# A change to a kernel

A Trainium2 kernel in Tile. Each change is traced through the code before it is run; then its result is given, and at the end why.

## The inputs

The reference program's inputs, by name, type and shape:

~~~text
x: float32 [128, 32, 256]
ctx_1024: float32 [128, 257, 256]
L0_xattn_Wq: float32 [256, 256]
L0_xattn_bq: float32 [256]
L0_xattn_Wk: float32 [256, 256]
L0_xattn_bk: float32 [256]
L0_xattn_Wv: float32 [256, 256]
L0_xattn_bv: float32 [256]
L0_attn_Wq: float32 [128, 256]
L0_attn_bq: float32 [128]
L0_attn_Wk: float32 [128, 256]
L0_attn_bk: float32 [128]
L0_attn_Wv: float32 [128, 256]
L0_attn_bv: float32 [128]
L0_attn_Wo: float32 [256, 128]
L0_attn_bo: float32 [256]
L0_ffn_w1: float32 [1024, 256]
L0_ffn_w2: float32 [256, 1024]
L1_xattn_wq: float32 [16, 16, 16]
L1_xattn_bq: float32 [16, 16]
L1_xattn_wk: float32 [16, 16, 16]
L1_xattn_bk: float32 [16, 16]
L1_xattn_wv: float32 [16, 16, 16]
L1_xattn_bv: float32 [16, 16]
L1_xattn_wo: float32 [256, 256]
L1_xattn_bo: float32 [256]
L1_attn_Wq: float32 [256, 256]
L1_attn_bq: float32 [256]
L1_attn_Wk: float32 [256, 256]
L1_attn_bk: float32 [256]
L1_attn_Wv: float32 [256, 256]
L1_attn_bv: float32 [256]
L1_ffn_router_w: float32 [8, 256]
L1_ffn_w1: float32 [8, 256, 1024]
L1_ffn_w2: float32 [8, 1024, 256]
~~~

## The kernel

This version passes the check below. Parts that the changes do not touch are left out, as marked.

~~~python
from contextlib import ExitStack
import concourse.bass as bass
import concourse.tile as tile
from concourse import mybir
from concourse._compat import with_exitstack
from concourse.masks import make_identity
F32 = mybir.dt.float32
BF16 = mybir.dt.bfloat16
I32 = mybir.dt.int32
AF = mybir.ActivationFunctionType
ALU = mybir.AluOpType
AX = mybir.AxisListType
PSUM = bass.MemoryType.PSUM
DRAM = bass.MemoryType.DRAM
P = 128
D = 256
S = 32
NB = 4
SK = 257
NKC = 2
LK = NKC * P
NH = 16
FF = 1024
E = 8
# ... lines 25 to 28 left out
MAGIC = 12582912.0
EPS = 1e-5
# ... lines 31 to 38 left out
def rounds_of_tiles(together):
    per, most, pairs = [], 0, 0
# ... lines 41 to 47 left out
class Slots:
    def __init__(self, items):
        self.free = [(0.0, i, t) for i, t in enumerate(items)]
        self.waiting = []
class Thread:
    def __init__(self, work, rank, at):
        self.work, self.rank, self.at = work, rank, at
        self.ask = None
        self.done = None
        self.waiting = []
class Order:
    LAG = {"PE": 300.0, "DVE": 130.0, "ACT": 150.0, "POOL": 90.0, "SP": 3500.0}
# ... lines 60 to 62 left out
    def __init__(self):
        self.until = dict.fromkeys(self.LAG, 0.0)
        self.idle = lambda ns: None
        self.recent = []
        self.array = 0.0
        self.ready = []
        self.table = None
        self.now = None
    def thread(self, work, rank, at=None):
        t = Thread(work, rank, self.now.at if at is None else at)
        outer, self.now = self.now, t
        self.go_on(t, None)
        self.now = outer
        return t
    def give(self, slots, item):
        at = self.now.at
        if slots.waiting:
            t = min(slots.waiting, key=lambda t: t.rank)
            slots.waiting.remove(t)
            t.at = max(t.at, at)
            outer, self.now = self.now, t
            self.go_on(t, item)
            self.now = outer
        else:
            slots.free.append((at, len(slots.free), item))
    def go_on(self, t, value):
        while True:
            try:
                ask = t.work.send(value)
            except StopIteration:
                t.done = t.at
                for w in t.waiting:
                    w.at = max(w.at, t.at)
                    outer, self.now = self.now, w
                    self.go_on(w, None)
                    self.now = outer
                return
            value = None
            if isinstance(ask, Slots):
                if not ask.free:
                    ask.waiting.append(t)
                    return
                best = min(ask.free, key=lambda f: f[:2])
                ask.free.remove(best)
                t.at = max(t.at, best[0])
# ... lines 108 to 114 stand in the diff
                t.at = max(t.at, ask.done)
            else:
                t.ask = ask
                self.ready.append(t)
                return
    def keep_busy(self, begin):
        at, since = self.until["PE"], begin - self.WINDOW
# ... lines 122 to 124 left out
        ns = self.idle(min(begin - at, self.SHARE * self.WINDOW - took))
        if ns:
            self.recent.append((at, at + ns, self.array - array))
            self.until["PE"] = at + ns
            self.filled = getattr(self, "filled", 0) + ns
    WINDOW = 3400.0
# ... lines 131 to 168 left out
def perceiver(ctx: ExitStack, tc: tile.TileContext, a: dict, out: bass.AP):
    nc = tc.nc
    n_tok = a["x"].shape[0]
    G = n_tok // P
    TOGETHER = routed_together(G)
    CAP = capacity(n_tok)
    REG = region(n_tok)
    ROUNDS = rounds_of_tiles(TOGETHER)
    NT = max(ROUNDS)
    DUMP = E * REG
    NOBODY = DUMP + P
    n_slots = NOBODY + P
    const = ctx.enter_context(tc.tile_pool(name="const", bufs=1))
    dram = ctx.enter_context(tc.tile_pool(name="dram", bufs=1, space=DRAM))
    small = ctx.enter_context(tc.tile_pool(name="small", bufs=6))
    x_rows = dram.tile([n_tok + P, D], F32, name="x_rows")
    slot_ids = dram.tile([n_slots, IDW], I32, name="slot_ids")
    def cload(name, shape, dtype=F32, eng=None):
        t = const.tile(shape, dtype, name=name)
        (eng or nc.sync).dma_start(t, a[name])
# ... lines 189 to 205 stand in the diff
    ident = const.tile([P, P], F32, name="ident")
    make_identity(nc, ident)
    identb = const.tile([P, P], BF16, name="identb")
    nc.vector.tensor_copy(identb, ident)
    ones = const.tile([P, P], F32, name="ones")
    nc.gpsimd.memset(ones, 1.0)
    mhalf = const.tile([P, 1], F32, name="mhalf")
    nc.gpsimd.memset(mhalf, -0.5)
    def keep_where(t, pattern, base, mult, fill, op=ALU.is_ge):
# ... lines 215 to 217 left out
    def blocks(t, size, fill):
        keep_where(t, [[-S, NB], [0, size]], 0, 1, fill)
        keep_where(t, [[S, NB], [0, size]], S - 1, -1, fill)
# ... lines 221 to 243 left out
    own2 = const.tile([P, 2], F32, name="own2")
    nc.vector.tensor_tensor(own2, own4[:, 0:2], own4[:, 2:4], ALU.add)
    to_own = const.tile([P, 2, 2, 2, 2, 16], F32, name="to_own")
    nc.gpsimd.memset(to_own, 0.0)
    for c in range(2):
        for i in range(2):
            for h in range(2):
                lo = (2 * c + h) * S
                nc.gpsimd.memset(to_own[lo : lo + S, i, c, i, h, :], 1.0)
    before = const.tile([P, P], F32, name="before")
# ... lines 254 to 263 left out
    logits = const.tile([P, G, E], F32, name="logits")
    counts = const.tile([P, 2, E], F32, name="counts")
    nc.vector.memset(counts, 0.0)
    done = const.tile([P, E], F32, name="done")
    nc.vector.memset(done, 0.0)
    w1q = const.tile([P, 2, FF], BF16, name="w1q")
    w2q = const.tile([P, 8, D], BF16, name="w2q")
    wscale = const.tile([P, 2], F32, name="wscale")
    fold0 = const.tile([P, 2, D], F32, name="fold0")
    fold0_b = const.tile([P, 2], F32, name="fold0_b")
    fold0_u = const.tile([P, 2], F32, name="fold0_u")
    fold0_c = const.tile([P, 1], F32, name="fold0_c")
    foldl = const.tile([P, 2, D], F32, name="foldl")
    foldl_b = const.tile([P, 2], F32, name="foldl_b")
    foldl_c = const.tile([P, 1], F32, name="foldl_c")
    fold1 = const.tile([P, 2, P], F32, name="fold1")
    fold1_b = const.tile([P, 2, 2], F32, name="fold1_b")
    fold1_u = const.tile([P, 2, 8], F32, name="fold1_u")
# ... lines 282 to 367 stand in the diff
    LANES = min(6, G)
    order = Order()
    def matmul(out, lhsT, rhs, **how):
        nc.tensor.matmul(out, lhsT=lhsT, rhs=rhs, **how)
        k, m = lhsT.shape[0], lhsT.shape[-1]
        n = 1
        for size in rhs.shape[1:]:
            n *= size
        order.array += k * m / (P * P) * n / 2.4 * (4 if rhs.dtype == F32 else 1)
    ps_s = Slots([[ps_keep.tile([P, 2 * LK], F32, name=f"sps{r}") for r in range(4)]])
    ps_g = Slots([ps_keep.tile([P, 512], F32, name=f"ps{i}") for i in range(4)])
    probs = Slots([keep.tile([P, 4 * LK], F32, name=f"probs{i}") for i in range(2)])
    tokens = Slots([keep.tile([P, D], F32, name=f"x{i}") for i in range(8)])
    halves_w = Slots([keep.tile([P, 2 * FF], F32, name=f"w{i}") for i in range(3)])
    in_turn = Slots([None])
    rows_in = Slots([keep.tile([P, D], F32, name=f"xt{i}") for i in range(3)])
    rows_mid = Slots(
# ... lines 385 to 391 left out
    class Parts:
        def __init__(self, name, n, of, size):
            self.all = keep.tile([P, of * size], F32, name=f"{name}{n}")
            self.parts = [self.all[:, i * size : (i + 1) * size] for i in range(of)]
            self.back = 0
# ... lines 397 to 434 left out
    class Lane:
        part = {
# ... lines 437 to 439 left out
        def __init__(self, i):
            self.i, self.made = i, {}
        def __call__(self, name, *shape):
            if name in self.part:
                of, lo, n = self.part[name]
                t = self(of, 2 * D)[:, lo : lo + n]
                return t if len(shape) == 1 else t.rearrange(self.dims[len(shape)], **dict(zip("abcd", shape)))
            if name not in self.made:
                self.made[name] = keep.tile([P, *shape], F32, name=f"{name}_{self.i}")
            return self.made[name]
    lanes = Slots([Lane(i) for i in range(LANES)])
    def idle(ns):
        n = int(ns // 220)
        free = [f for f in ps_s.free if f[0] <= order.until["PE"]]
        if n < 1 or not free:
# ... lines 455 to 461 stand in the diff
    def pe(ns, emit):
        return [("PE", ns, emit)]
    def dve(ns, emit):
        return [("DVE", ns, emit)]
# ... lines 466 to 469 left out
    def either(by_dve, by_pool, emit):
        return [("DVE", by_dve, lambda: emit(nc.vector)), ("POOL", by_pool, lambda: emit(nc.gpsimd))]
    def copy(out, in_, n):
        return [
            ("ACT", 60 + 0.815 * n, lambda: nc.scalar.copy(out, in_)),
            ("DVE", 67 + 1.035 * n, lambda: nc.vector.tensor_copy(out, in_)),
        ]
    def less_magic(out, in_, n):
        return [
            ("ACT", 60 + 0.845 * n, lambda: nc.scalar.activation(out, in_, AF.Copy, bias=-MAGIC)),
            ("DVE", 67 + 1.035 * n, lambda: nc.vector.tensor_scalar(out, in_, MAGIC, None, ALU.subtract)),
        ]
    def load_context(b, got):
        kT = yield from taken_from(keysT)
        yield [("SP", 450, lambda: nc.sync.dma_start(kT[0], a["ctxT"][b]), None, 0.0)]
        kn = yield from taken_from(keys)
        yield [("SP", 450, lambda: nc.sync.dma_start(kn[0], a["ctx"][b]), None, 0.0)]
        got.append((kT, kn))
    def layernorm(ln, xg):
        st, mv, rstd, xn = ln("st", 6), ln("mv", 2), ln("rstd", 1), ln("xn", D)
        def stats():
            nc.vector.bn_stats(st, xg)
            nc.vector.bn_aggr(mv, st)
        yield dve(552, stats)
        def root():
# ... lines 495 to 501 stand in the diff
        ps = yield ps_g
        pt = ps[:, 0:D].rearrange("p (c t) -> p c t", c=2)
        def turn():
            for c in range(2):
                nc.tensor.transpose(pt[:, c, :], x[:, c * P : (c + 1) * P], ident)
        yield pe(221, turn)
        yield copy(t, pt, D)
        order.give(ps_g, ps)
        return t
    def over_tokens(col, n):
        return col.unsqueeze(2).to_broadcast([P, n, P])
    def plus_columns(out, in_, col):
        def chunks():
            for c in range(2):
                nc.scalar.activation(out[:, c, :], in_[:, c, :], AF.Identity, bias=col[:, c : c + 1])
        return [
            ("ACT", 500, chunks),
            ("DVE", 335, lambda: nc.vector.tensor_tensor(out, in_, over_tokens(col, 2), ALU.add)),
# ... lines 520 to 522 left out
    def plus_row(xg, row):
        yield either(332, 740, lambda e: e.tensor_tensor(xg, xg, row, ALU.add))
    def products(out, pairs):
        for n, (lhsT, rhs) in enumerate(pairs):
            matmul(out, lhsT=lhsT, rhs=rhs, start=n == 0, stop=n == len(pairs) - 1)
    def folded_queries(xnT, ps, w):
        for oc in range(2):
            products(
                ps[:, oc * P : (oc + 1) * P],
                [(w[:, kc, oc * P : (oc + 1) * P], xnT[:, kc, :]) for kc in range(2)],
            )
    def over_keys(out, e, n, at=None):
        ps = at or (yield ps_g)
        by_key = ps[:, 0 : n * LK].rearrange("p (n c t) -> p n c t", n=n, c=NKC)
        def turn():
# ... lines 538 to 544 stand in the diff
    def cross_attention_0(g, ln, rank, loaded, kv):
        xg = ln.x
        xn = yield from layernorm(ln, xg)
        xb = order.thread(plus_row(xg, bv0), rank)
        xnT = yield from transposed(ln, xn, "xnT")
        qT, qb, nm, sums, ri = ln("qT", 2, P), ln("qb", 1), ln("nm", 1), ln("sums", 1), ln("ri", 1)
        ps = yield ps_g
        cps = ps[:, 256:257]
# ... lines 553 to 558 stand in the diff
        order.give(ps_g, ps)
        yield loaded
        sps = yield ps_g
        def scores():
            for c in range(2):
                for b in range(NB):
# ... lines 565 to 569 left out
        for kT, _ in kv[0:NB]:
            give_back(keysT, kT)
        def top():
            nc.vector.tensor_reduce(nm, sps[:, 0:SK], AX.X, ALU.max, negate=True)
            nc.vector.tensor_scalar(nm, nm, qb, qb, ALU.subtract, ALU.add)
        yield dve(645, top)
# ... lines 576 to 587 left out
        inverted = order.thread(one_step(dve(150, invert)), order.now.rank)
# ... lines 589 to 594 left out
        def average():
            for c in range(NKC):
                for b in range(NB):
# ... lines 598 to 602 left out
        order.give(probsT, pT)
        for _, kn in kv[0:NB]:
            give_back(keys, kn)
        av, last = ln("xn", D), kv[NB]
        yield dve(395, lambda: nc.vector.scalar_tensor_tensor(av, last, p_last, aps[:, 0:D], ALU.mult, ALU.add))
# ... lines 608 to 613 stand in the diff
        yield inverted
        yield dve(395, lambda: nc.vector.scalar_tensor_tensor(xg, ops[:, 0:D], ri, xg, ALU.mult, ALU.add))
        order.give(ps_g, ops)
    def masked_softmax(ln, sps, mask, scale, qb=None):
        sm, mx, nm, sums, ri = ln("sm", P), ln("mx", 1), ln("nm", 1), ln("sums", 1), ln("ri", 1)
        def top():
            nc.vector.tensor_tensor_reduce(
                out=sm, in0=sps[:, 0:P], in1=mask, scale=1.0, scalar=-3.0e38, op0=ALU.add, op1=ALU.max, accum_out=mx
            )
            if qb is None:
                nc.vector.tensor_scalar_mul(nm, mx, -scale)
            else:
                nc.vector.tensor_scalar(mx, mx, qb, None, ALU.add)
                nc.vector.scalar_tensor_tensor(nm, mx, -scale, qb, ALU.mult, ALU.add)
        yield dve(400 if qb is None else 560, top)
        order.give(ps_g, sps)
        yield act(
            400, lambda: nc.scalar.activation(sm, sm, AF.Exp, bias=nm, scale=scale, accum_out=sums), "exp"
        )
        inverted = order.thread(one_step(dve(75, lambda: nc.vector.reciprocal(ri, sums))), order.now.rank)
        ps = yield ps_g
        pT = ln("pTa", P)
        yield pe(110, lambda: nc.tensor.transpose(ps[:, 0:P], sm, ident))
        yield copy(pT, ps[:, 0:P], P)
        order.give(ps_g, ps)
        return pT, ri, inverted
# ... lines 640 to 645 stand in the diff
        ps = yield ps_g
        qkp = ps[:, 0:D].rearrange("p (c t) -> p c t", c=2)
        vps = ps[:, D : D + P]
        def project():
            for n, w in enumerate((wqa, wka)):
                products(qkp[:, n, :], [(w[:, kc, :], xnT[:, kc, :]) for kc in range(2)])
            products(vps, [(xnT[:, kc, :], wva[:, kc, :]) for kc in range(2)])
        yield pe(1335, project)
        yield plus_columns(qkT, qkp, cols[:, 12:14])
        yield dve(199, lambda: nc.vector.tensor_tensor(v[:, 0:P], vps, rows[:, 0, 0:P], ALU.add))
        order.give(ps_g, ps)
        sps = yield ps_g
        yield pe(221, lambda: products(sps[:, 0:P], [(qkT[:, 0, :], qkT[:, 1, :])]))
        pT, ri, inverted = yield from masked_softmax(ln, sps, causal, 128.0**-0.5)
        ops = yield ps_g
        yield pe(221, lambda: products(ops[:, 0:P], [(v[:, 0:P], pT)]))
        yield copy(oT, ops[:, 0:P], P)
        order.give(ps_g, ops)
        yps = yield ps_g
        yield pe(326, lambda: products(yps[:, 0:D], [(oT, woa)]))
        yield xb
        yield inverted
        yield dve(395, lambda: nc.vector.scalar_tensor_tensor(xg, yps[:, 0:D], ri, xg, ALU.mult, ALU.add))
        order.give(ps_g, yps)
    def rounded(ln, v, n):
        am, sc, worth = ln("am", 1), ln("sc", 1), ln(f"worth{n}", 1)
        def scale():
            nc.vector.tensor_reduce(am, v, AX.X, ALU.max, apply_absolute_value=True)
# ... lines 674 to 685 stand in the diff
        ps = yield ps_g
        pt = ps[:, 0:D].rearrange("p (c t) -> p c t", c=2)
        def turn():
            for c in range(2):
                nc.tensor.transpose(pt[:, c, :], xn[:, c * P : (c + 1) * P], ident)
        yield pe(221, turn)
        yield less_magic(xqT, pt, D)
        order.give(ps_g, ps)
        def half(f):
            hps = yield ps_g
            yield pe(
                440, lambda: products(hps, [(xqT[:, kc, :], w1q[:, kc, f * 512 : (f + 1) * 512]) for kc in range(2)])
            )
            yield act(
                590, lambda: nc.scalar.activation(h[:, f * 512 : (f + 1) * 512], hps, AF.Gelu, scale=worth), "gelu"
            )
            order.give(ps_g, hps)
        other = order.thread(half(1), order.now.rank)
        yield from half(0)
        yield other
        worth = yield from rounded(ln, h, 1)
        def quarter(n):
            ps = yield ps_g
            pt = ps.rearrange("p (c t) -> p c t", c=4)
            def turn():
                for c in range(4):
                    nc.tensor.transpose(pt[:, c, :], h[:, (4 * n + c) * P : (4 * n + c + 1) * P], ident)
            yield pe(388, turn)
            yield less_magic(hqT[:, 4 * n : 4 * n + 4, :], pt, 512)
            order.give(ps_g, ps)
        other = order.thread(quarter(1), order.now.rank)
# ... lines 717 to 719 left out
        yield pe(800, lambda: products(yps[:, 0:D], [(hqT[:, fc, :], w2q[:, fc, :]) for fc in range(8)]))
        order.give(ffn, buf)
        yield dve(395, lambda: nc.vector.scalar_tensor_tensor(xg, yps[:, 0:D], worth, xg, ALU.mult, ALU.add))
        order.give(ps_g, yps)
# ... lines 724 to 729 stand in the diff
        qb, last = qbl[:, 0], qbl[:, 1]
        ps = yield ps_g
        cps = ps[:, D : D + NH]
        def queries():
            for c in range(2):
                products(ps[:, c * P : (c + 1) * P], [(fold1[:, c, :], xnT[:, c, :])])
                products(cps[:, 8 * c : 8 * c + 8], [(xnT[:, c, :], fold1_u[:, c, :])])
        yield pe(888, queries)
        yield dve(85, lambda: nc.vector.tensor_tensor(qb_tok, cps, fold1_c, ALU.add))
        spread = ln("spread", 4, NB, 4)
        def moved():
            yield dve(
                137,
                lambda: nc.vector.tensor_tensor(
                    spread, qb_tok.rearrange("p (ch r) -> p ch r", ch=4).unsqueeze(2).to_broadcast([P, 4, NB, 4]),
                    own_b.unsqueeze(1).unsqueeze(3).to_broadcast([P, 4, NB, 4]), ALU.mult,
# ... lines 746 to 790 left out
        def pair(n):
# ... lines 792 to 794 left out
            for j, b in enumerate(bs):
                yield loaded[b]
                kT = kv[b][0][0]
                def scores():
                    for r in range(4):
                        for c in range(2):
                            matmul(
# ... lines 802 to 804 left out
                                start=True, stop=True, tile_position=(32 * r, 64 * c),
# ... lines 806 to 811 left out
            def top(s):
                for r in range(2 * s, 2 * s + 2):
                    nc.vector.tensor_reduce(nm[:, :, r], sps[r].rearrange("p (j k) -> p j k", j=2), AX.X, ALU.max)
                at = nm[:, :, 2 * s : 2 * s + 2]
                nc.vector.scalar_tensor_tensor(
# ... lines 817 to 823 stand in the diff
                    yield t
                if hf["avp"] is None:
                    def taken():
                        hf["avp"] = yield ps_g
                    if not hf["asked"]:
                        hf["asked"].append(order.thread(taken(), order.now.rank))
                    yield hf["asked"][0]
                avp = hf["avp"].rearrange("p (s b n) -> p s b n", s=2, b=NB)
                for j, b in enumerate(bs):
                    def products_of_keys():
                        for k in range(NKC):
                            for c in range(2):
                                for i in range(2):
                                    lo = 32 * (2 * c + i)
                                    matmul(
                                        avp[lo : lo + 32, s, b, :],
# ... lines 840 to 845 left out
            def half(s):
# ... lines 847 to 889 left out
        def over_top():
            nc.vector.tensor_tensor(nms, nms, qb, ALU.subtract)
            nc.vector.tensor_tensor(p_l, last, qb, ALU.add)
# ... lines 893 to 896 left out
        def inverse():
            nc.vector.tensor_tensor(sums, sums, by_r, ALU.add)
            nc.vector.reciprocal(ri[:, 0], sums)
# ... lines 900 to 902 left out
        rx = e[:, 0 : 4 * LK].rearrange("p (w n q) -> p w n q", w=2, q=S)
        for w in range(2):
            yield either(
                598, 1280,
                lambda e: e.tensor_tensor(
                    rx[:, w], ri[:, w].rearrange("p i s b -> p (i s b)").unsqueeze(2).to_broadcast([P, 16, S]),
                    same_q.unsqueeze(1).to_broadcast([P, 16, S]), ALU.mult,
                ),
# ... lines 911 to 929 stand in the diff
        yield dve(
            333,
            lambda: nc.vector.tensor_tensor(
                al.rearrange("p (n q) -> p n q", q=S), rps[:, D : 2 * D].rearrange("p (n q) -> p n q", q=S),
                last_v[:, g].rearrange("p s b -> p (s b)").unsqueeze(2).to_broadcast([P, 8, S]), ALU.mult,
            ),
        )
        order.give(ps_g, rps)
        yield either(332, 740, lambda e: e.tensor_tensor(aR, aR, al, ALU.add))
        ops = yield ps_g
        yield pe(757, lambda: products(ops[:, 0:D], [(aR[:, s * P : (s + 1) * P], wvo1[:, s, :]) for s in range(2)]))
        yield xb
        yield dve(335, lambda: nc.vector.tensor_tensor(xg, ops[:, 0:D], xg, ALU.add))
        order.give(ps_g, ops)
    def self_attention_1(g, ln):
# ... lines 945 to 950 stand in the diff
        yield plus_columns(qT, ps[:, 0:D].rearrange("p (c t) -> p c t", c=2), foldl_b)
        order.give(ps_g, ps)
        sps = yield ps_g
        yield pe(440, lambda: products(sps[:, 0:P], [(qT[:, oc, :], xnT[:, oc, :]) for oc in range(2)]))
        vps = yield ps_g
        yield pe(765, lambda: products(vps[:, 0 : D + 1], [(xnT[:, kc, :], wvl[:, kc, :]) for kc in range(2)]))
        def values():
            nc.vector.tensor_tensor(qb, vps[:, D : D + 1], foldl_c, ALU.add)
            nc.vector.tensor_tensor(v, vps[:, 0:D], rows[:, 2, :], ALU.add)
# ... lines 960 to 963 left out
        yield pe(326, lambda: products(ops[:, 0:D], [(pT, v)]))
        yield inverted
        yield dve(395, lambda: nc.vector.scalar_tensor_tensor(xg, ops[:, 0:D], ri, xg, ALU.mult, ALU.add))
        order.give(ps_g, ops)
    def router(g, ln):
        xg = ln.x
        sent = [order.thread(locked(at_out, "POOL", 1000, lambda: nc.gpsimd.dma_start(out[g * P : (g + 1) * P, :], xg)), order.now.rank)]
        xn = yield from layernorm(ln, xg)
# ... lines 972 to 975 left out
        ps = yield ps_g
# ... lines 977 to 992 left out
    def scatter(dst, idx, src, op=ALU.bypass):
# ... lines 994 to 1001 left out
    def route(r):
# ... lines 1003 to 1006 left out
        def made(name, *shape, dtype=F32):
# ... lines 1008 to 1048 left out
        ps = yield ps_g
        rps = ps[:, 0 : 4 * RB * E].rearrange("p (n k i e) -> p n k i e", n=2, k=2, i=RB)
# ... lines 1051 to 1056 left out
        rank = made("rank", 2, RB, E)
# ... lines 1058 to 1130 left out
    def tiles_of_round(r):
        n = ROUNDS[r]
        work, last = route_work, r == len(ROUNDS) - 1
# ... lines 1134 to 1141 left out
        over = lambda t: t.unsqueeze(1).to_broadcast(te)
        tiles = iota_t[:, 0:n].unsqueeze(2).to_broadcast(te)
        def there():
            two = work.tile([P, 2, E], F32, name="t_two")
            nc.vector.tensor_scalar_min(two, counts, float(CAP))
            nc.vector.tensor_tensor(full, two[:, 0, :], two[:, 1, :], ALU.add)
            nc.vector.tensor_scalar(full, full, 1.0 / TS, (1 if last else -1) * (TS - 1) / (2.0 * TS), ALU.mult, ALU.add)
            nc.vector.tensor_scalar(full, full, MAGIC, MAGIC, ALU.add, ALU.subtract)
            nc.vector.tensor_tensor(full, full, done, ALU.subtract)
# ... lines 1151 to 1178 left out
        order.now.made = i_row, i_exp
# ... lines 1180 to 1187 left out
    def expert_tile(r, t, i_row, i_exp):
        after = sum(TOGETHER[: r + 1]) + 0 + (t + 0) // 2
# ... lines 1190 to 1193 left out
        w1, w2 = [], []
# ... lines 1195 to 1215 left out
        mid = yield rows_mid
        ps = yield ps_g
        pt = ps[:, 0:D].rearrange("p (c t) -> p c t", c=2)
        def turn():
# ... lines 1220 to 1228 left out
        wk = w1[0].rearrange("p (kc f) -> p kc f", kc=2)
        for half in range(2):
# ... lines 1231 to 1242 left out
        order.give(halves_w, w1[0])
        yield landed[1]
        wf = w2[0].rearrange("p (fc d) -> p fc d", fc=8)
        yps = yield ps_g
        for f in range(0, 8, 2):
            def back():
                for fc in range(f, f + 2):
                    matmul(
                        yps[:, 0:D], lhsT=hT[:, fc, :], rhs=wf[:, fc, :], start=fc == 0, stop=fc == 7
                    )
            yield [("PE", 757, back, None, 400.0)]
        order.give(halves_w, w2[0])
        order.give(rows_mid, mid)
# ... lines 1256 to 1258 left out
            ("DVE", 395, lambda: nc.vector.tensor_scalar(y, yps[:, 0:D], gate, None, ALU.mult)),
            ("ACT", 372, lambda: nc.scalar.mul(y, yps[:, 0:D], gate)),
        ]
        order.give(ps_g, yps)
# ... lines 1263 to 1268 stand in the diff
        yield whole
        for b in range(NB):
            yield from load_context(g * NB + b, kv)
        order.give(whole, None)
        last = yield last_rows
        yield [("SP", 450, lambda: nc.sync.dma_start(last, a["ctx_last"][g * NB : (g + 1) * NB].unsqueeze(1).to_broadcast([NB, S, D])))]
        kv.append(last)
    def load_one(b, kv):
        yield from load_context(b, kv)
        yield order.LAG["SP"]
    def tokens_of(g, x):
        yield [("SP", 450, lambda: nc.sync.dma_start(x, a["x"][g * P : (g + 1) * P, :]))]
    def group(g):
        rank = order.now.rank
        x = yield tokens
        there = order.thread(tokens_of(g, x), rank)
# ... lines 1285 to 1292 left out
        loaded = [order.thread(load_one(g * NB + b, kv[b]), (g, 1 + b)) for b in range(NB)]
        yield from feed_forward_0(g, ln)
        yield from cross_attention_1(g, ln, rank, loaded, kv)
# ... lines 1296 to 1299 left out
    def all_groups():
        for g in range(G):
            done_groups.append(order.thread(group(g), (g, 0)))
        g = 0
        for r, n in enumerate(TOGETHER):
            g += n
            routed.append(order.thread(route_after(r, done_groups[g - n : g], routed[-1:] or [tables_set]), (g, 0)))
        return
        yield
    def route_after(r, groups, before_it):
        for t in groups + before_it:
            yield t
# ... lines 1312 to 1317 stand in the diff
    main.close()
def laid_out(i):
    import numpy as np
    f = {k: np.asarray(v) for k, v in i.items()}
    a = {}
    def in_chunks(w):
        return w.reshape(-1, P, w.shape[1]).transpose(1, 0, 2)
    n_b = f["x"].shape[0]
    a["x"] = f["x"].reshape(n_b * S, D)
    a["ctx"] = f["ctx_1024"][:, :LK].reshape(n_b, NKC, P, D).transpose(0, 2, 1, 3)
    last = a["ctx_last"] = f["ctx_1024"][:, LK]
    a["ctxT"] = f["ctx_1024"].reshape(n_b, SK, 2, P).transpose(0, 3, 2, 1)
    col = lambda n: f[n].reshape(-1, P).T
    a["cols"] = np.concatenate(
        [
            col(n)
# ... lines 1334 to 1340 left out
    rows = np.zeros((5, D), np.float32)
# ... lines 1342 to 1352 left out
    bdq, bdk = (np.zeros((P, 2, P), np.float32) for _ in range(2))
    bdb = np.zeros((P, 2, 8), np.float32)
# ... lines 1355 to 1360 left out
    bdv = np.zeros((P, 2, P), np.float32)
# ... lines 1362 to 1373 left out
    w1 = f["L1_ffn_w1"].reshape(E, 2, P, FF).transpose(0, 2, 1, 3).reshape(E * P, 2 * FF)
    w2 = f["L1_ffn_w2"].reshape(E, 8, P, D).transpose(0, 2, 1, 3).reshape(E * P, 2 * FF)
# ... lines 1376 to 1396 left out
~~~

## The check

Each version is built for the chip and then run in the instruction-level simulator with its race detector on. The run must end, and the outputs must be finite and agree with the reference within bounds. A version can fail by a data race, a semaphore race, a deadlock, NaN or inf, wrong values, a read of memory that it has not written, or a refusal by the build. The simulator fills memory that was never written with NaN and refuses most reads of bytes that still belong to an earlier tile. Tile gives a tile its slot at its first write; tiles of one tag take their slots in the order in which the code first writes them, while other ready work may be reordered; a deadlock over slots is found when the kernel is built.

## Change 1, to the kernel above

~~~diff
--- before.py
+++ after.py
@@ -108,7 +108,7 @@
                 value = best[2]
             elif isinstance(ask, float):
                 t.at += ask
-            elif isinstance(ask, Thread):
+            elif not isinstance(ask, list):
                 if ask.done is None:
                     ask.waiting.append(t)
                     return
@@ -189,17 +189,12 @@
         return t
     cols = cload("cols", [P, 14])
     rows = const.tile([P, 3, D], F32, name="rows")
-    nc.sync.dma_start(rows, a["rows"][0:3].partition_broadcast(P))
-    wv0 = cload("wv0", [P, 2, D])
-    wqa = cload("wqa", [P, 2, P])
-    wka = cload("wka", [P, 2, P])
-    wva = cload("wva", [P, 2, P])
-    woa = cload("woa", [P, D])
-    wr = cload("wr", [P, 2, E])
-    last_s = cload("last_s", [P, G, 2, NB])
-    last_v = cload("last_v", [P, G, 2, NB])
+    wv0, wva = const.tile([P, 2, D], F32, name="wv0"), const.tile([P, 2, P], F32, name="wva")
+    wqa, wka = const.tile([P, 2, P], F32, name="wqa"), const.tile([P, 2, P], F32, name="wka")
+    woa, wr = const.tile([P, D], F32, name="woa"), const.tile([P, 2, E], F32, name="wr")
+    last_s = const.tile([P, G, 2, NB], F32, name="last_s")
+    last_v = const.tile([P, G, 2, NB], F32, name="last_v")
     wvl = const.tile([P, 2, D + 1], F32, name="wvl")
-    nc.sync.dma_start(wvl[:, :, 0:D], a["wvl"])
     bv0 = const.tile([P, D], F32, name="bv0")
     nc.scalar.dma_start(bv0, a["rows"][3].partition_broadcast(P))
     nc.vector.tensor_scalar_mul(bv0, bv0, 1.0 / 16)
@@ -282,86 +277,6 @@
     fold1_c = const.tile([P, NH], F32, name="fold1_c")
     wvo1 = const.tile([P, 2, D], F32, name="wvo1")
     bo1 = const.tile([P, D], F32, name="bo1")
-    with tc.tile_pool(name="prep", bufs=1) as prep, tc.tile_pool(name="ps_p", bufs=3, space=PSUM) as ps_m:
-        def pload(name, shape):
-            t = prep.tile(shape, F32, name=name)
-            nc.scalar.dma_start(t, a[name])
-            return t
-        def over_columns(col):
-            t = prep.tile([P, 2, P], F32, name="over", tag="over", bufs=2)
-            nc.vector.tensor_copy(t, col.unsqueeze(2).to_broadcast([P, 2, P]))
-            return t
-        for wq, wk, n, fold, fold_b, fold_c, scale in (
-            ("wq0", "wk0", 0, fold0, fold0_b, fold0_c, 1.0), ("wql", "wkl", 8, foldl, foldl_b, foldl_c, 1.0 / 16),
-        ):
-            wq, wk = pload(wq, [P, 2, D]), pload(wk, [P, 2, D])
-            bq, bk = cols[:, n : n + 2], cols[:, n + 2 : n + 4]
-            for jc in range(2):
-                fps = ps_m.tile([P, D], F32, name="fps", tag="m")
-                for ec in range(2):
-                    nc.tensor.matmul(
-                        fps, lhsT=wq[:, ec, jc * P : (jc + 1) * P], rhs=wk[:, ec, :], start=ec == 0, stop=ec == 1
-                    )
-                nc.vector.tensor_scalar_mul(fold[:, jc, :], fps, scale)
-            cps = ps_m.tile([P, 5], F32, name="cps", tag="m")
-            bqs = over_columns(bq)
-            for jc in range(2):
-                for col, w, b in ((jc, wk, bq), (2 + jc, wq, bk)):
-                    for ec in range(2):
-                        nc.tensor.matmul(
-                            cps[:, col : col + 1], lhsT=w[:, ec, jc * P : (jc + 1) * P], rhs=b[:, ec : ec + 1],
-                            start=ec == 0, stop=ec == 1,
-                        )
-            for ec in range(2):
-                nc.tensor.matmul(
-                    cps[:, 4:5], lhsT=bqs[:, ec, :], rhs=bk[:, ec : ec + 1], start=ec == 0, stop=ec == 1
-                )
-            nc.vector.tensor_scalar_mul(fold_b, cps[:, 0:2], scale)
-            if n == 0:
-                nc.vector.tensor_copy(fold0_u, cps[:, 2:4])
-            else:
-                nc.vector.tensor_scalar_mul(wvl[:, :, D], cps[:, 2:4], scale)
-            nc.vector.tensor_scalar_mul(fold_c, cps[:, 4:5], scale)
-        bdq, bdk, bdb = pload("bdq", [P, 2, P]), pload("bdk", [P, 2, P]), pload("bdb", [P, 2, 8])
-        bdv, wo1 = pload("bdv", [P, 2, P]), pload("wo1", [P, 2, D])
-        bqs, bvs = over_columns(cols[:, 4:6]), over_columns(cols[:, 6:8])
-        for c in range(2):
-            fps = ps_m.tile([P, P], F32, name="fps", tag="m")
-            nc.tensor.matmul(fps, lhsT=bdq[:, c, :], rhs=bdk[:, c, :], start=True, stop=True)
-            nc.vector.tensor_scalar_mul(fold1[:, c, :], fps, 0.25)
-            cps = ps_m.tile([P, 17], F32, name="cps", tag="m")
-            nc.tensor.matmul(cps[:, 0:1], lhsT=bdk[:, c, :], rhs=cols[:, 4 + c : 5 + c], start=True, stop=True)
-            nc.tensor.matmul(cps[:, 1:9], lhsT=bdq[:, c, :], rhs=bdb[:, c, :], start=True, stop=True)
-            nc.tensor.matmul(cps[:, 9:17], lhsT=bqs[:, c, :], rhs=bdb[:, c, :], start=True, stop=True)
-            b1 = small.tile([P, 1], F32, name="b1")
-            nc.vector.tensor_scalar_mul(b1, cps[:, 0:1], 0.25)
-            nc.vector.tensor_scalar(fold1_b[:, c, :], own2, b1, None, ALU.mult)
-            nc.vector.tensor_scalar_mul(fold1_u[:, c, :], cps[:, 1:9], 0.25)
-            nc.vector.tensor_scalar_mul(fold1_c[:, 8 * c : 8 * c + 8], cps[:, 9:17], 0.25)
-            wps = ps_m.tile([P, D], F32, name="wps", tag="m")
-            nc.tensor.matmul(wps, lhsT=bdv[:, c, :], rhs=wo1[:, c, :], start=True, stop=True)
-            nc.vector.tensor_copy(wvo1[:, c, :], wps)
-        bps = ps_m.tile([P, D], F32, name="bps", tag="m")
-        for c in range(2):
-            nc.tensor.matmul(bps, lhsT=bvs[:, c, :], rhs=wo1[:, c, :], start=c == 0, stop=c == 1)
-        nc.scalar.dma_start(bo1, a["rows"][4].partition_broadcast(P))
-        nc.vector.tensor_tensor(bo1, bps, bo1, ALU.add)
-        for n, (name, shape, wq) in enumerate((("w1", [P, 2, FF], w1q), ("w2", [P, 8, D], w2q))):
-            w = prep.tile(shape, F32, name=f"{name}_raw", tag="w_raw", bufs=2)
-            nc.sync.dma_start(w, a[name])
-            wf, wqf = w.rearrange("p a b -> p (a b)"), wq.rearrange("p a b -> p (a b)")
-            part = small.tile([P, 1], F32, name="part")
-            nc.vector.tensor_reduce(part, wf, AX.X, ALU.add, apply_absolute_value=True)
-            tot = ps_m.tile([P, 1], F32, name="tot", tag="m")
-            nc.tensor.matmul(tot, lhsT=ones, rhs=part, start=True, stop=True)
-            s = wscale[:, n : n + 1]
-            nc.vector.tensor_scalar(s, tot, 1.0 / (FF * D), EPS, ALU.mult, ALU.max)
-            inv = small.tile([P, 1], F32, name="inv")
-            nc.vector.reciprocal(inv, s)
-            nc.vector.tensor_scalar(wf, wf, inv, -1.0, ALU.mult, ALU.max)
-            nc.vector.tensor_scalar(wf, wf, 1.0, MAGIC, ALU.min, ALU.add)
-            nc.vector.tensor_scalar(wqf, wf, MAGIC, None, ALU.subtract)
-            nc.vector.tensor_scalar_mul(s, s, 1.0 / 127.0)
     main = ExitStack()
     keep = main.enter_context(tc.tile_pool(name="keep", bufs=1))
     ps_keep = main.enter_context(tc.tile_pool(name="ps_keep", bufs=1, space=PSUM))
@@ -455,7 +370,7 @@
             return 0.0
         f = free[0]
         for i in range(n):
-            matmul(f[2][i % 4][:, 0:P], lhsT=ones, rhs=bo1[:, 0:P], start=True, stop=True)
+            matmul(f[2][i % 4][:, 0:P], lhsT=ones, rhs=ident, start=True, stop=True)
         ps_s.free[ps_s.free.index(f)] = (order.until["PE"] + 220.0 * n, *f[1:])
         return 220.0 * n
     order.idle = idle
@@ -495,7 +410,7 @@
             nc.gpsimd.tensor_scalar(rstd, mv[:, 1:2], EPS, None, ALU.add)
             nc.gpsimd.tensor_tensor(rstd, rstd, mhalf, ALU.pow)
         yield pool(770, root)
-        yield either(322, 660, lambda e: e.tensor_scalar(xn, xg, mv[:, 0:1], rstd, ALU.subtract, ALU.mult))
+        yield either(326, 1250, lambda e: e.tensor_scalar(xn, xg, mv[:, 0:1], rstd, ALU.subtract, ALU.mult))
         return xn
     def transposed(ln, x, name):
         t = ln(name, 2, P)
@@ -538,7 +453,7 @@
             for i in range(n):
                 for c in range(NKC):
                     nc.tensor.transpose(by_key[:, i, c, :], e[:, i * LK + c * P : i * LK + (c + 1) * P], ident)
-        yield pe(195 * n, turn)
+        yield pe(205 * n, turn)
         yield copy(out, by_key, n * LK)
         if not at:
             order.give(ps_g, ps)
@@ -553,6 +468,7 @@
         def queries():
             folded_queries(xnT, ps, fold0)
             products(cps, [(xnT[:, kc, :], fold0_u[:, kc : kc + 1]) for kc in range(2)])
+        yield from there("fold0")
         yield pe(1253, queries)
         yield plus_columns(qT, ps[:, 0:D].rearrange("p (c t) -> p c t", c=2), fold0_b)
         yield dve(70, lambda: nc.vector.tensor_tensor(qb, cps, fold0_c, ALU.add))
@@ -608,6 +524,7 @@
         order.give(last_rows, last)
         order.give(ps_g, aps)
         aT = yield from transposed(ln, av, "xnT")
+        yield from there("wv0")
         ops = yield ps_g
         yield pe(757, lambda: products(ops[:, 0:D], [(aT[:, dc, :], wv0[:, dc, :]) for dc in range(2)]))
         yield xb
@@ -640,6 +557,7 @@
     def self_attention_0(g, ln, rank):
         xg = ln.x
         xn = yield from layernorm(ln, xg)
+        yield from there("rows", "attention")
         xb = order.thread(plus_row(xg, rows[:, 1, :]), rank)
         xnT = yield from transposed(ln, xn, "xnT")
         qkT, v, oT = ln("qT", 2, P), ln("xn", D), ln("oT", P)
@@ -674,12 +592,13 @@
             nc.vector.tensor_scalar(worth, am, EPS, wscale[:, n : n + 1], ALU.max, ALU.mult)
             nc.vector.tensor_scalar(am, am, EPS, 1.0 / 127.0, ALU.max, ALU.mult)
             nc.vector.reciprocal(sc, am)
-        yield dve(710 + v.shape[1], scale)
+        yield dve(700 + v.shape[1], scale)
         yield dve(130 + 0.53 * v.shape[1], lambda: nc.vector.tensor_scalar(v, v, sc, MAGIC, ALU.mult, ALU.add))
         return worth
     def feed_forward_0(g, ln):
         xg = ln.x
         xn = yield from layernorm(ln, xg)
+        yield from there("w1", "w2")
         worth = yield from rounded(ln, xn, 0)
         buf = yield ffn
         h, xqT, hqT = buf
@@ -724,6 +643,7 @@
     def cross_attention_1(g, ln, rank, loaded, kv):
         xg = ln.x
         xn = yield from layernorm(ln, xg)
+        yield from there("second", "last")
         xb = order.thread(plus_row(xg, bo1), rank)
         xnT = yield from transposed(ln, xn, "xnT")
         qx, qb_tok, qbl = ln("qx", 2, NB, 2, S), ln("qb_tok", NH), ln("qb1", 2, NB, 4)
@@ -817,7 +737,7 @@
                     at, at, -1.0, less_last[:, bs[0] : bs[0] + 2, 2 * s : 2 * s + 2], ALU.mult, ALU.min
                 )
             def tops(s):
-                yield dve(1270, lambda: top(s))
+                yield dve(1396, lambda: top(s))
             found = [order.thread(tops(s), order.now.rank) for s in range(2)]
             def average(s, tails, pT):
                 for t in tails:
@@ -911,19 +831,17 @@
             )
         rps = yield ps_g
         for w in range(2):
-            yield pe(
-                757,
-                lambda: products(
-                    rps[:, w * D : (w + 1) * D],
-                    [
-                        (
-                            to_own[:, i].rearrange("p a b c d -> p (a b c d)"),
-                            rx[:, w, 8 * i : 8 * i + 8].rearrange("p n q -> p (n q)"),
+            def to_averages():
+                for c in range(2):
+                    for i in range(2):
+                        lo = 32 * (2 * c + i)
+                        matmul(
+                            rps[lo : lo + 32, w * D : (w + 1) * D],
+                            lhsT=to_own[64 * c : 64 * c + 64, i, c, i].rearrange("p h w -> p (h w)"),
+                            rhs=rx[64 * c : 64 * c + 64, w, 8 * i : 8 * i + 8].rearrange("p n q -> p (n q)"),
+                            start=True, stop=True, tile_position=(64 * c, lo),
                         )
-                        for i in range(2)
-                    ],
-                ),
-            )
+            yield pe(520, to_averages)
         order.give(probs, e)
         aR, al = ln("xn", D), ln("xnT", 2, P).rearrange("p c t -> p (c t)")
         yield dve(330, lambda: nc.vector.tensor_tensor(aR, aT.rearrange("p s t -> p (s t)"), rps[:, 0:D], ALU.mult))
@@ -945,6 +863,7 @@
         xg = ln.x
         xn = yield from layernorm(ln, xg)
         xnT = yield from transposed(ln, xn, "xnT")
+        yield from there("queries")
         qT, v, qb = ln("qT", 2, P), ln("xn", D), ln("qb", 1)
         ps = yield ps_g
         yield pe(888, lambda: folded_queries(xnT, ps, foldl))
@@ -1263,6 +1182,142 @@
         yield from locked(at_out, "POOL", 1620, lambda: scatter(out, ids[:, 0:1], y, ALU.add))
         order.give(rows_out, y)
         order.give(ids_of, ids)
+    def loads(*pairs):
+        for dst, src in pairs:
+            yield [("SP", 450, lambda: nc.sync.dma_start(dst, src), None, 0.0)]
+        yield order.LAG["SP"]
+    def over_columns(t, col):
+        yield dve(290, lambda: nc.vector.tensor_copy(t, col.unsqueeze(2).to_broadcast([P, 2, P])))
+    def folded(wq, wk, over, n, fold, fold_b, fold_c, fold_u, scale):
+        bq, bk = cols[:, n : n + 2], cols[:, n + 2 : n + 4]
+        ps = yield ps_g
+        def squares():
+            for jc in range(2):
+                products(ps[:, jc * D : (jc + 1) * D], [(wq[:, ec, jc * P : (jc + 1) * P], wk[:, ec, :]) for ec in range(2)])
+        yield pe(1600, squares)
+        yield dve(590, lambda: nc.vector.tensor_scalar_mul(fold.rearrange("p a b -> p (a b)"), ps, scale))
+        order.give(ps_g, ps)
+        yield from over_columns(over, bq)
+        cps = yield ps_g
+        def columns():
+            for jc in range(2):
+                for col, w, b in ((jc, wk, bq), (2 + jc, wq, bk)):
+                    products(cps[:, col : col + 1], [(w[:, ec, jc * P : (jc + 1) * P], b[:, ec : ec + 1]) for ec in range(2)])
+            products(cps[:, 4:5], [(over[:, ec, :], bk[:, ec : ec + 1]) for ec in range(2)])
+        yield pe(2200, columns)
+        def biases():
+            nc.vector.tensor_scalar_mul(fold_b, cps[:, 0:2], scale)
+            nc.vector.tensor_scalar_mul(fold_u, cps[:, 2:4], scale)
+            nc.vector.tensor_scalar_mul(fold_c, cps[:, 4:5], scale)
+        yield dve(220, biases)
+        order.give(ps_g, cps)
+    def queries_and_keys():
+        w = yield halves_w
+        mid = yield rows_mid
+        parts = [w[:, i * 2 * D : (i + 1) * 2 * D].rearrange("p (c d) -> p c d", c=2) for i in range(4)]
+        over = mid[1][:, 0:2, :]
+        yield from loads((parts[0], a["wq0"]), (parts[1], a["wk0"]))
+        made["last_loaded"] = order.thread(loads((parts[2], a["wql"]), (parts[3], a["wkl"])), (2, 1))
+        yield from folded(parts[0], parts[1], over, 0, fold0, fold0_b, fold0_c, fold0_u, 1.0)
+        made["fold0"].end()
+        yield made["last_loaded"]
+        yield made["wvl"]
+        order.now.rank = (1, 1)
+        yield from folded(parts[2], parts[3], over, 8, foldl, foldl_b, foldl_c, wvl[:, :, D], 1.0 / 16)
+        order.give(halves_w, w)
+        order.give(rows_mid, mid)
+    def second_attention():
+        mid = yield rows_mid
+        h = mid[1].rearrange("p f t -> p (f t)")
+        part = lambda i, n, m: h[:, i * P : (i + n) * P].rearrange("p (c d) -> p c d", c=2)[:, :, 0:m]
+        bdq, bdk, bdv = part(0, 2, P), part(2, 2, P), part(4, 2, P)
+        over = part(6, 2, P)
+        wo1 = yield rows_in
+        wo2 = yield rows_in
+        wo = (wo1, wo2)
+        bdb = mid[0][:, :, 0:8]
+        yield from loads(
+            (bdq, a["bdq"]), (bdk, a["bdk"]), (bdb, a["bdb"]), (bdv, a["bdv"]), (wo1, a["wo1"][:, 0, :]), (wo2, a["wo1"][:, 1, :]),
+            (bo1, a["rows"][4].partition_broadcast(P)),
+        )
+        yield from over_columns(over, cols[:, 4:6])
+        for c in range(2):
+            ps = yield ps_g
+            def squares():
+                matmul(ps[:, 0:P], lhsT=bdq[:, c, :], rhs=bdk[:, c, :], start=True, stop=True)
+                matmul(ps[:, P : P + 1], lhsT=bdk[:, c, :], rhs=cols[:, 4 + c : 5 + c], start=True, stop=True)
+                matmul(ps[:, P + 1 : P + 9], lhsT=bdq[:, c, :], rhs=bdb[:, c, :], start=True, stop=True)
+                matmul(ps[:, P + 9 : P + 17], lhsT=over[:, c, :], rhs=bdb[:, c, :], start=True, stop=True)
+                matmul(ps[:, D : 2 * D], lhsT=bdv[:, c, :], rhs=wo[c], start=True, stop=True)
+            yield pe(1300, squares)
+            def scaled():
+                nc.vector.tensor_scalar_mul(fold1[:, c, :], ps[:, 0:P], 0.25)
+                b1 = small.tile([P, 1], F32, name="b1")
+                nc.vector.tensor_scalar_mul(b1, ps[:, P : P + 1], 0.25)
+                nc.vector.tensor_scalar(fold1_b[:, c, :], own2, b1, None, ALU.mult)
+                nc.vector.tensor_scalar_mul(fold1_u[:, c, :], ps[:, P + 1 : P + 9], 0.25)
+                nc.vector.tensor_scalar_mul(fold1_c[:, 8 * c : 8 * c + 8], ps[:, P + 9 : P + 17], 0.25)
+            yield dve(520, scaled)
+            yield copy(wvo1[:, c, :], ps[:, D : 2 * D], D)
+            order.give(ps_g, ps)
+        yield from over_columns(over, cols[:, 6:8])
+        bps = yield ps_g
+        yield pe(760, lambda: products(bps[:, 0:D], [(over[:, c, :], wo[c]) for c in range(2)]))
+        yield dve(335, lambda: nc.vector.tensor_tensor(bo1, bps[:, 0:D], bo1, ALU.add))
+        order.give(ps_g, bps)
+        for t in wo:
+            order.give(rows_in, t)
+        order.give(rows_mid, mid)
+    def ternary(n, name, wq):
+        w = yield halves_w
+        wqf = wq.rearrange("p a b -> p (a b)")
+        yield from loads((w, a[name].rearrange("p a b -> p (a b)")))
+        part, inv, s = small.tile([P, 1], F32, name=f"part{n}"), small.tile([P, 1], F32, name=f"inv{n}"), wscale[:, n : n + 1]
+        yield dve(2190, lambda: nc.vector.tensor_reduce(part, w, AX.X, ALU.add, apply_absolute_value=True))
+        ps = yield ps_g
+        yield pe(220, lambda: matmul(ps[:, 0:1], lhsT=ones, rhs=part, start=True, stop=True))
+        def bounded():
+            nc.vector.tensor_scalar(s, ps[:, 0:1], 1.0 / (FF * D), EPS, ALU.mult, ALU.max)
+            nc.vector.reciprocal(inv, s)
+            nc.vector.tensor_scalar(w, w, inv, -1.0, ALU.mult, ALU.max)
+        yield dve(1350, bounded)
+        order.give(ps_g, ps)
+        def rounded_up():
+            nc.vector.tensor_scalar(w, w, 1.0, MAGIC, ALU.min, ALU.add)
+            nc.vector.tensor_scalar_mul(s, s, 1.0 / 127.0)
+        yield dve(1210, rounded_up)
+        half = len(wqf.shape) and FF
+        for i in range(2):
+            yield less_magic(wqf[:, i * half : (i + 1) * half], w[:, i * half : (i + 1) * half], half)
+        order.give(halves_w, w)
+    class Mark:
+        def __init__(self):
+            self.done, self.waiting = None, []
+        def end(self):
+            self.done = order.now.at
+            for w in self.waiting:
+                w.at = max(w.at, self.done)
+                outer, order.now = order.now, w
+                order.go_on(w, None)
+                order.now = outer
+    made = {"fold0": Mark()}
+    def prepare():
+        made["rows"] = order.thread(loads((rows, a["rows"][0:3].partition_broadcast(P))), (0, 1))
+        made["wvl"] = order.thread(loads((wvl[:, :, 0:D], a["wvl"])), (2, 1))
+        made["queries"] = order.thread(queries_and_keys(), (-1, 0))
+        made["wv0"] = order.thread(loads((wv0, a["wv0"])), (0, 1))
+        made["attention"] = order.thread(
+            loads((wqa, a["wqa"]), (wka, a["wka"]), (wva, a["wva"]), (woa, a["woa"])), (0, 1)
+        )
+        made["w1"] = order.thread(ternary(0, "w1", w1q), (0, 1))
+        made["w2"] = order.thread(ternary(1, "w2", w2q), (0, 1))
+        made["second"] = order.thread(second_attention(), (0, 1))
+        made["last"] = order.thread(loads((last_s, a["last_s"]), (last_v, a["last_v"]), (wr, a["wr"])), (1, 1))
+        return
+        yield
+    def there(*names):
+        for n in names:
+            yield made[n]
     route_work = main.enter_context(tc.tile_pool(name="route_work", bufs=1))
     rounds_done = []
     def load(g, kv):
@@ -1312,6 +1367,7 @@
         yield from route(r)
     routed, done_groups = [], []
     with tc.manual_schedule():
+        order.thread(prepare(), (-1, 0), 0.0)
         tables_set = order.thread(set_tables(), (-1, 0), 0.0)
         order.thread(all_groups(), (-1, 0), 0.0)
         order.run()
~~~

### Trace

1. Hunks in order.
 - `go_on`: any ask that is not Slots, float or list is treated as a waitable with `done` and `waiting`.
 - Const loads: `rows`, `wv0`, `wqa`, `wka`, `wva`, `woa`, `wr`, `last_s`, `last_v`, `wvl` keep their tiles and lose their early DMAs.
 - The `prep` and `ps_p` pools and all fold work are removed.
 - `idle`: rhs `bo1` becomes `ident`.
 - Cost numbers change in `layernorm`, `over_keys`, `rounded`, `tops`.
 - `there(...)` waits go into the cross/self attentions and `feed_forward_0`.
 - `to_averages` replaces two full-array products with tiled ones into `rps`.
 - New: `loads`, `over_columns`, `folded`, `queries_and_keys`, `second_attention`, `ternary`, `Mark`, `prepare`, `there`; `prepare` runs first under the manual schedule.

2. The dispatcher. Slots and floats are tested earlier. `pe`, `dve`, `copy`, `either` and `less_magic` return lists, so they fall to `else`. `Mark` has `done` and `waiting`. `order.LAG["SP"]` is 3500.0, a float. A finished thread at time 0.0 still passes `is None` correctly.

3. Names. Inside `group`, `there = order.thread(...)` is local, as is `def there()` in `tiles_of_round`, and `def made` in `route`; the attention functions see the outer `there` and `made`. Do keys exist in time? `prepare` has no ask of its own, so it runs to its `return` at once, before `all_groups` is started. `made["wvl"]` is set before the thread that uses it. No KeyError.

4. First write of each const before its read.
 - `fold0*`: `cross_attention_0` waits on the Mark, ended after the first `folded`.
 - `wv0`: waited before `ops`.
 - `rows` and the four attention weights: before `plus_row(xg, rows[:, 1, :])`.
 - `w1q`, `w2q`, `wscale`: before `rounded`, which reads `wscale`.
 - `bo1`, `fold1*`, `wvo1`, `last_s`, `last_v`, `wr`: before `cross_attention_1` goes on; the router's `wr` comes later.
 - `foldl*` and `wvl`: `there("queries")`, and that thread itself waits `made["wvl"]` before writing column D.
 - `idle` could run before `bo1` is loaded, but it now reads `ident`, written by `make_identity` in setup.

 The new reads follow their writers in emission order, and Tile derives the semaphores. Whether a left-out setup line reads `last_s` is not shown.

5. Borrowed buffers. `halves_w` items are [P, 2048]; four parts of 512 columns match [P,2,256]. Three items exist and the takers at the start are `queries_and_keys`, `ternary(0)`, `ternary(1)`: three, so none waits. `rows_mid`: `mid[1]` rearranged as `p f t`; `part(0,2)`, `(2,2)`, `(4,2)`, `(6,2)` cover columns 0-255, 256-511, 512-767, 768-1023, disjoint if `mid[1]` holds 8 chunks as `hT[:, fc, :]` with fc to 7 indicates. `bdb = mid[0][:, :, 0:8]` is [P,2,8]; its tile line is left out. `rows_in` has three, two are taken, each [P,256] for one half of `wo1`. If `rows_mid` had a single item, `second_attention` would wait holding nothing, while `queries_and_keys` waits only on loads and `ps_g`. No cycle there.

6. Is there a cycle over `ps_g`? `cross_attention_0` takes `ps = yield ps_g` and only then does `yield from there("fold0")`, while `folded` needs `ps_g` twice. Four lanes holding all four banks would stop `folded` for ever. Timeline by model: `wq0`, `wk0` issue at 0-900 on SP if rank (-1,0) leads; +3500 gives about 4400. Squares 1600+300, scale 590+130, over 290+130: `cps` is asked at about 7400. Group 0's x cannot issue before about 900-1350, so lands near 4850; layernorm 552+130, 770+90, 326+130, then transposition 221+300 and a copy of about 330+130 put its hold near 7800. Later groups are behind it on POOL by 770 each, so four holds would come beyond 10000. `folded` asks first, and `give` hands a bank to the lowest rank, which is -1. A bank held by `transposed`, `ternary` or `second_attention` comes back by itself. The ready-list lines are left out, but the margin is about three groups. The second `folded`, at rank (1,1), runs after `made["fold0"].end()`, when holders can proceed.

7. `Mark.end` resumes waiters while the queries generator is running. Could a waiter re-enter it? `queries_and_keys` is in no waiting list at that moment, so `go_on` touches other generators only. `order.now` is restored.

8. PSUM flags in the new products. `folded.squares`: columns 0-255 accumulate over two matmuls, finish, then columns 256-511 start. The Trainium skill's page on PSUM says a `first_mm` clears bits of the bank but not data; no group is open across another's start. `columns` and the second attention's columns 0:128, 128, 129:137, 137:145, 256:512 likewise run one group at a time, inside 512 fp32. DVE reads take one PSUM tensor input each; `bo1` adds `bps` with an SBUF operand.

9. `ternary` values. `s` = max(tot/(FF·D), EPS); `inv` is taken before `s` is multiplied by 1/127. w·inv is bounded by -1, then by 1, plus MAGIC, and `less_magic` subtracts MAGIC into bf16. `half` is 1024, two trips cover 0-1023 and 1024-2047. It matches the removed arithmetic. `fold_u` for the last layer is `wvl[:, :, D]`, scaled 1/16 as before; `fold0_u` scales by 1.0.

10. `to_averages`. For c=0,i=0: lo=0, rows 0-63, output partitions 0-31. c=0,i=1: lo=32. c=1,i=0: rows 64-127, lo=64. c=1,i=1: lo=96. Old row (a,b,h,d) had a nonzero only at partitions of block 2a+h with i=b; block 2a+h lies in 64a..64a+63, and `to_own[..., i, c, i]` is exactly that [64, 32]. The values agree, all 128 rows are written for both w, and `w` is read while the generator stands at that trip.

11. Is it a bank conflict? Row tiles 0 and 64 write the same bank with nothing between. The Trainium skill's PSUM page quotes AWS that different row tiles may not access one bank at once, yet the measured error is for one bank × quadrant. Here row tile 0 writes only quadrants 0 and 1, row tile 64 only 2 and 3, also for w=1. Quadrants never mix, so the measured error does not cover it; the quoted wider wording leaves some doubt. Tile 64×32 with positions (64c, lo) matches operand start partitions 64c and output starts 0/32/64/96.

12. Space. The removed `prep` pool lay where `keep` later stands. `small` gains two [P,1] tags with six slots; growth is small and the total cannot be formed.

13. Weighing. No certain fault appears. The riskiest new accesses are the bank held over `there("fold0")`, closed by `t = min(slots.waiting, key=lambda t: t.rank)` with the timeline of step 6, and the two row tiles into `rps`, closed by `rps[lo : lo + 32, ...]` in separate quadrants. A pass is the forecast, with deadlock or a bank conflict as the remaining risks.

Verdict before the run: it passes the check (chance of passing: 75 in 100).

### Result

The version passed the check. It also gave the right result on a Trainium2 chip.

## Why change 1 passed

A near version read memory that it had not written, or went out of bounds:

~~~text
RuntimeError: Attempt to read data for sbuf tensor bo1_183 (id: 53) accessed memory that's uninitialized
~~~

From that version to this one:

~~~diff
--- before.py
+++ after.py
@@ -371,5 +371,5 @@
         f = free[0]
         for i in range(n):
-            matmul(f[2][i % 4][:, 0:P], lhsT=ones, rhs=bo1[:, 0:P], start=True, stop=True)
+            matmul(f[2][i % 4][:, 0:P], lhsT=ones, rhs=ident, start=True, stop=True)
         ps_s.free[ps_s.free.index(f)] = (order.until["PE"] + 220.0 * n, *f[1:])
         return 220.0 * n
~~~

The easiest place to break was the filler matmul in `idle`. It fires whenever the order finds PE time to fill, and no `there(...)` guards it. In the kernel before the change, `bo1` was written in the setup section, by `nc.scalar.dma_start(bo1, ...)` and the add of `bps`, ahead of everything that `order` emits. The change moves both writes into `second_attention`, a thread that loads many operands first. `cross_attention_1` is covered by `yield from there("second", "last")`, but `idle` is called from `keep_busy` and waits on no thread.

The near version kept `rhs=bo1[:, 0:P]`, and its run stopped on an uninitialized read of `bo1_183`. Only that operand differs between the two versions, so a filler matmul emitted before the load of `bo1` is the reader, though the message names the tensor and not the instruction. Tile orders a read behind writes already emitted, so an earlier read gets no wait.

With `rhs=ident` the filler reads a tile that `make_identity(nc, ident)` writes in setup, as `nc.gpsimd.memset(ones, 1.0)` does for `lhsT`. The shape stays [P, P]. The rule comes from the message and the check's statement about unwritten memory.

The trace in hindsight. The forecast was right. Step 4 decided it: "`idle` could run before `bo1` is loaded, but it now reads `ident`" is exactly what the near version shows. Step 13 nevertheless ranked two other accesses as riskiest and left this one out.

Step 6 rests on left-out ready-list lines and a modelled timeline; the pass settles that no cycle over `ps_g` stopped `folded` for this schedule. Steps 4 and 5 rest partly on unseen lines for `last_s` and `rows_mid`; the run met no failure there.

Step 11 left open whether row tiles 0 and 64 in one bank conflict. Recounted, they write quadrants 0, 1 and 2, 3, and the chip run gave the right result.

To carry over. When a constant's load moves from setup into a scheduled thread, list every reader of that tile, including filler work that waits on no thread, and check that each is emitted after the write or reads something still written in setup.
